# A change to a kernel

A Trainium2 kernel in raw Bass. Each change is traced through the code before it is run; then its result is given, and at the end why.

## The inputs

From the reference program:

~~~python
kernel_name = 'mk_flamingo_gated_d2_seqx_r8_d456e7'
~~~

The reference program's inputs, by name, type and shape:

~~~text
x: float32 [16, 64, 512]
ctx_4096: float32 [16, 64, 512]
g_xattn: float32 [2]
g_ffn: float32 [2]
L0_xattn_Wq: float32 [64, 64]
L0_xattn_bq: float32 [64]
L0_xattn_Wk: float32 [64, 64]
L0_xattn_bk: float32 [64]
L0_xattn_Wv: float32 [64, 64]
L0_xattn_bv: float32 [64]
L0_ffn_gate: float32 [8, 16]
L0_ffn_kernel: float32 [512, 512]
L0_ffn_bias: float32 [512]
L0_ffn_lora_A: float32 [16, 32, 512]
L0_ffn_lora_B: float32 [16, 512, 32]
L0_ffn_lora_A_shared: float32 [32, 512]
L0_ffn_lora_B_shared: float32 [512, 32]
L1_xattn_Wq: float32 [64, 64]
L1_xattn_bq: float32 [64]
L1_xattn_Wk: float32 [64, 64]
L1_xattn_bk: float32 [64]
L1_xattn_Wv: float32 [64, 64]
L1_xattn_bv: float32 [64]
L1_xattn_Wo: float32 [64, 64]
L1_xattn_bo: float32 [64]
L1_ffn_quantized_weights: int8 [512, 512]
L1_ffn_scale_values: float32 [4096, 1]
L1_ffn_bias: float32 [512]
~~~

## The kernel

This version passes the check below. Parts that the changes do not touch are left out, as marked.

~~~python
from contextlib import ExitStack
import concourse.bass as bass
from concourse import mybir
F32 = mybir.dt.float32
F32R = mybir.dt.float32r
I8 = mybir.dt.int8
I32 = mybir.dt.int32
ALU = mybir.AluOpType
ACT = mybir.ActivationFunctionType
AX = mybir.AxisListType
P = 128
C = 64
T = 512
NB = 16
PAIRS = NB * C // P
KC = T // P
H = 8
E = T // H
# ... lines 19 to 21 left out
Q1 = C + 1
def flamingo_two_layers(nc, a, out):
    with ExitStack() as ctx:
        def sb(name, shape, dt=F32):
            return ctx.enter_context(nc.sbuf_tensor(name, shape, dt))
        def ps(name, shape):
            return ctx.enter_context(nc.psum_tensor(name, shape, F32))
        def sem(name):
            return ctx.enter_context(nc.semaphore(name))
        scores = [ps("scores0", [P, 2, T]), ps("scores1", [P, 2, T])]
        bank_a = ps("bank_a", [P, T])
        bank_b = ps("bank_b", [P, T])
        gen = ps("gen", [P, 2, T])
        g6, g7 = gen[:, 0, :], gen[:, 1, :]
        ident = sb("ident", [P, P])
# ... lines 37 to 39 left out
        tg = sb("tg", [P, 4])
        GX0, GX1, GF0, GF1 = range(4)
        wq_twice = sb("wq_twice", [C, 2, C])
        wk_bk = sb("wk_bk", [C, Q1])
        bq0 = sb("bq0", [C, 1])
        m_hi = sb("m_hi", [P, Q1], F32R)
        m_lo = sb("m_lo", [C, Q1], F32R)
        qk_bias = sb("qk_bias", [Q1, 1])
# ... lines 48 to 54 stand in the diff
        bo_col = sb("bo_col", [P, 1])
        kern = sb("kern", [P, KC, T])
        kern_hi = sb("kern_hi", [P, KC, T], F32R)
# ... lines 58 to 62 left out
        gate_t = sb("gate_t", [NL, PAIRS])
        sel_a = sb("sel_a", [NL, KC, 4, R])
        sel_b = sb("sel_b", [NL, NL, PAIRS])
        gate_p = sb("gate_p", [P, 5 * PAIRS])
        eq_r = sb("eq_r", [P, R])
        eq_o = sb("eq_o", [P, PAIRS])
        mix_a = sb("mix_a", [P, KC * PAIRS, R])
        mix_b = sb("mix_b", [P, PAIRS, PAIRS])
# ... lines 71 to 74 left out
        low_b = sb("low_b", [Q1, PAIRS, T])
# ... lines 76 to 82 left out
        x_ln = sb("x_ln", [P, T])
        x_res = sb("x_res", [P, T])
        ctx2 = sb("ctx2", [P, 2, T])
        ca = sb("ca", [Q1, 2, T], F32R)
        cb = sb("cb", [P, 2, T], F32R)
        qa = sb("qa", [Q1, 2, T], F32R)
        qb = sb("qb", [P, 2, T], F32R)
        neg_max = sb("neg_max", [P, 2, KC])
        prob = sb("prob", [P, 2, KC, T])
# ... lines 92 to 99 stand in the diff
        var_eps = [sb(f"var_eps{i}", [P, 1]) for i in range(4)]
        rstd = [sb(f"rstd{i}", [P, 1]) for i in range(4)]
        norm = [sb(f"norm{i}", [P, T]) for i in range(4)]
        ctx1 = sb("ctx1", [P, T])
        xt_hi = sb("xt_hi", [P, KC, P], F32R)
        xt_lo = sb("xt_lo", [P, KC, P], F32R)
        low = sb("low", [Q1, P])
        x2 = sb("x2", [P, T])
        k1t = sb("k1t", [P, KC, P])
        q1t = sb("q1t", [P, KC, P])
        v1 = sb("v1", [P, T])
        head_max = sb("head_max", [P, H])
        shifted = sb("shifted", [P, H, E])
        prob1 = sb("prob1", [P, H, E])
        head_sum = sb("head_sum", [P, H])
        head_rec = sb("head_rec", [P, H])
        prob1t = sb("prob1t", [P, H, E])
        heads = sb("heads", [P, T])
        x3 = sb("x3", [P, T])
        x3b = sb("x3b", [P, T])
        yt_hi = sb("yt_hi", [P, KC, P], F32R)
        yt_lo = sb("yt_lo", [P, KC, P], F32R)
        x4 = sb("x4", [P, T])
# ... lines 123 to 135 left out
        row_bias_done = sem("row_bias_done")
# ... lines 137 to 155 left out
        x_ln_in = sem("x_ln_in")
        x_res_in = sem("x_res_in")
        ctx2_in = sem("ctx2_in")
        ctx1_in = sem("ctx1_in")
        stored = sem("stored")
# ... lines 161 to 164 left out
        ln_done = [sem(f"ln_done{i}") for i in range(4)]
        ca_done = sem("ca_done")
        cb_hi_done = sem("cb_hi_done")
# ... lines 168 to 174 stand in the diff
        row_done = sem("row_done")
        tr_ready = sem("tr_ready")
        exp_done = sem("exp_done")
        half_done = sem("half_done")
        sum_done = sem("sum_done")
        v0_ready = sem("v0_ready")
# ... lines 181 to 186 stand in the diff
        k1_ready = sem("k1_ready")
        k1_done = sem("k1_done")
        v1_ready = sem("v1_ready")
        v1_done = sem("v1_done")
        xt_ready = sem("xt_ready")
        xt_hi_done = sem("xt_hi_done")
        xt_lo_done = sem("xt_lo_done")
        low_a_done = sem("low_a_done")
        low_ready = sem("low_ready")
        low_done = sem("low_done")
# ... lines 197 to 204 left out
        hsum_done = sem("hsum_done")
        hrec_done = sem("hrec_done")
        pt_ready = sem("pt_ready")
        pt_done = sem("pt_done")
        o1_ready = sem("o1_ready")
        heads_done = sem("heads_done")
        wo_ready = sem("wo_ready")
        x3_done = sem("x3_done")
        x3b_done = sem("x3b_done")
        yt_ready = sem("yt_ready")
        yt_hi_done = sem("yt_hi_done")
# ... lines 216 to 222 stand in the diff
        def rows_of(dram, p):
            return dram[bass.ds(p * P, P), :]
        def whole(ap):
            return ap.rearrange("p a b -> p (a b)")
        block = ctx.enter_context(nc.Block())
        def passed(eng):
            eng.sem_inc(waits_passed, 1)
        def run(eng, before, step):
# ... lines 231 to 255 stand in the diff
                sp.dma_start(lora_a[:], a["L0_ffn_lora_A"].rearrange("(c n) r i -> (n r) c i", n=4)).then_inc(w_lora, 16)
                sp.dma_start(lora_b[:], a["L0_ffn_lora_B"].rearrange("n (a o) r -> (n a) o r", a=PAIRS)).then_inc(w_lora, 16)
                sp.dma_start(share_a[:], a["L0_ffn_lora_A_shared"]).then_inc(w_lora, 16)
                sp.dma_start(share_b[:], a["L0_ffn_lora_B_shared"].rearrange("(k p) r -> p k r", p=P)).then_inc(w_lora, 16)
                sp.dma_start(gate_t[:], a["L0_ffn_gate"].rearrange("b n -> n b"), allow_slow_non_contiguous=True).then_inc(w_lora, 16)
                sp.dma_start(low_b[C:Q1], a["L0_ffn_bias"].unsqueeze(0).unsqueeze(0).broadcast_to([1, PAIRS, T])).then_inc(w_lora, 16)
# ... lines 262 to 290 stand in the diff
            def before():
                def load(dst, src):
                    act.dma_start(dst, src).then_inc(w_small, 16)
                for k in range(2):
                    load(wq_twice[:, k, :], a["L0_xattn_Wq"])
                load(wk_bk[:, 0:C], a["L0_xattn_Wk"])
                load(wk_bk[:, C:Q1], a["L0_xattn_bk"].unsqueeze(1))
                load(bq0[:], a["L0_xattn_bq"].unsqueeze(1))
                load(gates[:, 0:2], a["g_xattn"].partition_broadcast(P))
                load(gates[:, 2:4], a["g_ffn"].partition_broadcast(P))
                for n, name in ((V0, "L0_xattn_Wv"), (WQ, "L1_xattn_Wq"), (WK, "L1_xattn_Wk"),
# ... lines 302 to 311 stand in the diff
            def prepare_ffn0():
                act.wait_ge(w_ffn0, 16 * KC)
                nc.scalar.activation(kern_hi[:], kern[:], ACT.Copy).then_inc(kern_hi_done, 1)
                for k in range(KC):
                    act.wait_ge(ae_ready, k + 1)
                    nc.scalar.activation(ae_hi[:, :, k, :], gen[:, k % 2, 0:PAIRS * R].rearrange("p (b r) -> p b r", b=PAIRS),
                                         ACT.Copy).then_inc(ae_hi_done, 1)
                act.wait_ge(sh_ready, 1)
                nc.scalar.activation(low_a_hi[:, :, R:2 * R], g6[:, 0:P].rearrange("p (k r) -> p k r", k=KC),
                                     ACT.Copy).then_inc(ae_hi_done, 1)
            def prepare_ffn1():
# ... lines 323 to 359 stand in the diff
                    act.wait_ge(pt_ready, t)
                    pt = gen[0:E].rearrange("e g (h d) -> e (g h) d", d=P)
# ... lines 362 to 367 stand in the diff
            run(act, before, step)
        @block.tensor
        def _(pe):
            mm = nc.tensor.matmul
            def before():
                pe.wait_ge(w_small, 16 * N_SMALL)
                mm(bank_a[:, 0:Q1], whole(wq_twice[:]), wk_bk[:], start=True, stop=True).then_inc(m_ready, 1)
                mm(bank_b[0:Q1, 0:1], wk_bk[:], bq0[:], start=True, stop=True).then_inc(m_ready, 1)
                pe.wait_ge(pool_const, 1)
                pe.wait_ge(dve_const, 1)
                for n in range(5):
                    last = nc.tensor.transpose(scores[0][:, n // 4, (n % 4) * P:(n % 4) * P + P], diag[:, n, :], ident[:])
                last.then_inc(diag_ready, 1)
            def prepare_ffn0():
                pe.wait_ge(w_lora, 16 * N_LORA)
# ... lines 383 to 386 left out
                mm(g6[:, KC * PAIRS:5 * PAIRS], whole(sel_b[:]), gate_t[:], start=True, stop=True).then_inc(gate_ready, 1)
# ... lines 388 to 420 left out
            def make_qk(t):
                pe.wait_ge(cb_lo_done, t + 1)
                pe.wait_ge(ca_done, t + 1)
# ... lines 424 to 427 left out
                for b in range(2):
                    to = (bank_a, bank_b)[b][0:Q1, :]
                    mm(to, m_hi[:], cb[:, b, :], start=True, stop=False)
                    mm(to, m_lo[:], ca[0:C, b, :], start=False, stop=True).then_inc(qk_ready, 1)
            def natural(t, b, g):
                pe.wait_ge(qa_done, t * 2 + (b + 1))
                if b == 0 and g == 0 and isinstance(t, int) and t == 0:
                    pe.wait_ge(diag_done, 5)
                elif b == 0 and not (isinstance(t, int) and t == 0):
# ... lines 437 to 439 left out
                for j in range(2):
                    c = 2 * g + j
                    last = mm(scores[g][:, j, :], qa[:, b, c * P:c * P + P], ca[:, b, :], start=True, stop=True)
                last.then_inc(nat_ready, 1)
# ... lines 444 to 450 stand in the diff
                    last = nc.tensor.transpose(bank_b[0:1, c * P:c * P + P], neg_max[:, b, c:c + 1], ident[:])
# ... lines 452 to 458 stand in the diff
                    pe.wait_ge(exp_done, t * 4 + (g + 1))
                for j in range(2):
                    c = 2 * g + j
                    mm(scores[g][:, j, :], ca[:, b, c * P:c * P + P], qa[:, b, :], start=True, stop=False)
                    last = mm(scores[g][:, j, :], cb[:, b, c * P:c * P + P], qb[:, b, :], start=False, stop=True)
# ... lines 464 to 470 stand in the diff
                last.then_inc(v0_ready, 1)
            def numerator(t):
                pe.wait_ge(v0_done, t + 1)
                for c in range(KC):
                    if c % 2 == 0:
                        pe.wait_ge(exp_done, t * 4 + (3 + c // 2))
                    for b in range(2):
                        last = mm(bank_a[C * b:C * b + C, :], v0[:, c, C * b:C * b + C], prob[:, b, c, :],
                                  start=(c == 0), stop=(c == KC - 1))
                last.then_inc(num_ready, 1)
            def denominator(t):
                pe.wait_ge(sum_done, t * 2 + 2)
                for b in range(2):
                    last = mm(bank_b[C * b:C * b + C, :], ones[:], prob_sum[:, b, :], start=True, stop=True)
                last.then_inc(den_ready, 1)
            def make_k1(t):
# ... lines 487 to 506 stand in the diff
                pe.wait_ge(low_a_done, t * 2)
# ... lines 508 to 527 stand in the diff
                if Cc:
                    pe.wait_ge(x4_done, t - 1)
                else:
                    pe.wait_ge(low_done, t)
                passed(pe)
                for h in range(H):
                    rows = slice(E * (h % 2), E * (h % 2) + E)
                    for b in range(2):
                        cols = slice(C * b, C * b + C)
                        last = mm(gen[cols, h % 2, (h // 2) * E:(h // 2) * E + E], q1t[rows, h // 2, cols],
                                  k1t[rows, h // 2, cols], start=True, stop=True)
                last.then_inc(s1_ready, 1)
            def turn_probs(t):
                pe.wait_ge(p1_done, t)
                passed(pe)
                for n in range(H):
                    last = nc.tensor.transpose(gen[0:E, n // 4, (n % 4) * P:(n % 4) * P + P], prob1[:, n, :], ident[:])
                last.then_inc(pt_ready, 1)
            def head_values(t):
                pe.wait_ge(pt_done, t * 2)
                passed(pe)
                for h in range(H):
                    n = (h % 2) * (H // 2) + h // 2
                    for b in range(2):
                        rows = slice(C * b, C * b + C)
                        last = mm(g6[rows, h * E:h * E + E], prob1t[rows, n, :], v1[rows, h * E:h * E + E],
                                  start=True, stop=True)
# ... lines 555 to 575 stand in the diff
                    project(t)
                if A:
                    make_qk(t)
                if B:
                    make_v1(t)
                if A:
                    natural(t, 0, 0)
                    natural(t, 0, 1)
                if B:
                    turn_x(t, Cc)
                    low_rank(t)
                if A:
# ... lines 588 to 615 left out
                if B:
                    head_values(t)
                if isinstance(t, int) and t == 0:
                    prepare_ffn0()
                    prepare_ffn1()
            run(pe, before, step)
        @block.vector
        def _(dve):
# ... lines 624 to 628 left out
                v.bn_aggr(mean_var[i][:], stats[i][:]).then_inc(mv_done[i], 1)
            def ln_apply(i, src, count):
# ... lines 631 to 636 stand in the diff
                v.memset(ca[C:Q1].bitcast(F32), 1.0)
                v.memset(low[C:Q1, :], 1.0).then_inc(dve_const, 1)
                dve.wait_ge(m_ready, 1)
                v.tensor_copy(m_hi[:], bank_a[:, 0:Q1]).then_inc(m_hi_done, 1)
                dve.wait_ge(m_ready, 2)
                v.tensor_copy(qk_bias[:], bank_b[0:Q1, 0:1]).then_inc(m_done, 1)
                dve.wait_ge(m_hi_done, 1)
                v.tensor_tensor(m_lo[:], bank_a[0:C, 0:Q1], m_hi[0:C, :].bitcast(F32), ALU.subtract).then_inc(m_done, 2)
                dve.wait_ge(tg_done, 1)
                dve.wait_ge(diag_ready, 1)
                for n in range(5):
                    src = scores[0][:, n // 4, (n % 4) * P:(n % 4) * P + P]
                    if n in (V0, WO):
                        v.tensor_scalar(diag_t[:, n, :], src, tg[:, (GX0 if n == V0 else GX1):][:, 0:1], None,
# ... lines 651 to 657 stand in the diff
                dve.wait_ge(pool_const, 2)
                v.tensor_reduce(eq_r[:], ident[:].rearrange("p (q r) -> p r q", q=4), AX.X, ALU.add).then_inc(gate_done, 1)
                v.tensor_reduce(eq_o[:], ident[:].rearrange("p (n o) -> p o n", n=NL), AX.X, ALU.add).then_inc(gate_done, 1)
                dve.wait_ge(gate_ready, 1)
                v.tensor_copy(gate_p[:], g6[:, 0:5 * PAIRS]).then_inc(gate_done, 1)
                dve.wait_ge(gate_done, 3)
                v.tensor_tensor(mix_a[:], gate_p[:, 0:KC * PAIRS].unsqueeze(2).broadcast_to([P, KC * PAIRS, R]),
                                eq_r[:].unsqueeze(1).broadcast_to([P, KC * PAIRS, R]), ALU.mult).then_inc(mix_done, 1)
                v.tensor_tensor(mix_b[:], gate_p[:, KC * PAIRS:].unsqueeze(2).broadcast_to([P, PAIRS, PAIRS]),
                                eq_o[:].unsqueeze(1).broadcast_to([P, PAIRS, PAIRS]), ALU.mult).then_inc(mix_done, 1)
                for k in range(KC):
                    dve.wait_ge(ae_hi_done, k + 1)
                    v.tensor_tensor(ae_lo[:, :, k, :], gen[:, k % 2, 0:PAIRS * R].rearrange("p (b r) -> p b r", b=PAIRS),
                                    ae_hi[:, :, k, :].bitcast(F32), ALU.subtract).then_inc(ae_lo_done, 1)
                dve.wait_ge(ae_hi_done, KC + 1)
                v.tensor_tensor(low_a_lo[:, :, R:2 * R], g6[:, 0:P].rearrange("p (k r) -> p k r", k=KC),
                                low_a_hi[:, :, R:2 * R].bitcast(F32), ALU.subtract).then_inc(ae_lo_done, 1)
                dve.wait_ge(sh_ready, 2)
                v.tensor_copy(share_bt[R:2 * R, :], g7[0:R, :]).then_inc(sh_done, 1)
                dve.wait_ge(sh_done, 1)
                v.tensor_copy(low_b[R:2 * R], share_bt[R:2 * R, :].unsqueeze(1).broadcast_to([R, PAIRS, T])).then_inc(low_b_done, 1)
# ... lines 679 to 683 left out
                v.tensor_tensor(kern_lo[:], kern[:], kern_hi[:].bitcast(F32), ALU.subtract).then_inc(kern_lo_done, 1)
            def prepare_ffn1():
                dve.wait_ge(w_ffn1, 16 * N_FFN1)
                dve.wait_ge(kern_lo_done, 1)
                for k in range(KC):
                    v.tensor_tensor(kern[:, k, :].rearrange("p (j i) -> p j i", i=QB_),
                                    q8[:, k, :].rearrange("p (j i) -> p j i", i=QB_),
                                    q_scale[:, k, :].unsqueeze(2).broadcast_to([P, T // QB_, QB_]), ALU.mult).then_inc(w1_deq, 1)
                v.tensor_scalar(b1_row[:], b1_row[:], tg[:, GF1:GF1 + 1], None, ALU.mult).then_inc(b1_done, 1)
                for k in range(KC):
                    dve.wait_ge(w1_hi_done, k + 1)
                    v.tensor_tensor(w1_lo[:, k, :], gen[:, k % 2, :], w1_hi[:, k, :].bitcast(F32),
                                    ALU.subtract).then_inc(w1_lo_done, 1)
            def maximum(t, b, g):
                dve.wait_ge(nat_ready, t * 4 + (2 * b + g + 1))
                v.tensor_reduce(neg_max[:, b, 2 * g:2 * g + 2], scores[g][:], AX.X, ALU.max,
                                negate=True).then_inc(max_done, 1)
# ... lines 701 to 725 stand in the diff
                if A:
# ... lines 727 to 741 stand in the diff
                    ln_stats(0, x_ln, t + 1)
                    maximum(t, 1, 0)
                    shift_row(t, 0)
# ... lines 745 to 777 stand in the diff
                    v.tensor_reduce(head_max[:].rearrange("p (g h) -> p g h", g=2), s1, AX.X, ALU.max).then_inc(hmax_done, 1)
                    dve.wait_ge(hmax_done, t)
# ... lines 780 to 805 stand in the diff
            run(dve, before, step)
        @block.gpsimd
        def _(pool):
            g = nc.gpsimd
            def ln_rstd(i, count):
                pool.wait_ge(mv_done[i], count)
                passed(pool)
                g.tensor_scalar(var_eps[i][:], mean_var[i][:, 1:2], EPS, 1.0, ALU.add, ALU.mult).then_inc(eps_done[i], 1)
                pool.wait_ge(eps_done[i], count)
                g.tensor_tensor(rstd[i][:], var_eps[i][:], neg_half[:], ALU.pow).then_inc(rstd_done[i], 1)
            def before():
                g.memset(neg_half[:], -0.5)
                g.memset(ones[:], 1.0)
                g.memset(low_a_hi[:, :, 2 * R:].bitcast(F32), 0.0)
                g.memset(low_a_lo[:, :, 2 * R:].bitcast(F32), 0.0)
                g.memset(sel_a[:], 0.0).then_inc(pool_zero, 1)
                g.memset(sel_b[:], 0.0).then_inc(pool_zero, 1)
                g.memset(ident[:], 0.0).then_inc(pool_zero, 1)
                pool.wait_ge(pool_zero, 3)
                g.affine_select(out=ident[:], in_=ident[:], compare_op=ALU.not_equal, fill=1.0, base=0,
                                pattern=[[-1, P]], channel_multiplier=1).then_inc(pool_const, 1)
                g.affine_select(out=sel_a[:], in_=sel_a[:], compare_op=ALU.not_equal, fill=1.0, base=0,
# ... lines 828 to 834 stand in the diff
                    ln_rstd(3, t - 1)
                if B:
                    if isinstance(t, int) and t == 1:
                        pool.wait_ge(ae_lo_done, 5)
                        pool.wait_ge(ae_hi_done, 5)
                    else:
                        pool.wait_ge(low_ready, t - 1)
                    for full, part in ((ae_hi, low_a_hi), (ae_lo, low_a_lo)):
                        g.tensor_copy(part[:, :, 0:R],
                                      full[:].rearrange("p b k r -> p (b k r)")[:, bass.ds((t - 1) * KC * R, KC * R)]
                                      .rearrange("p (k r) -> p k r", k=KC).bitcast(F32)).then_inc(low_a_done, 1)
                if Cc:
                    pool.wait_ge(x3_done, t - 1)
                    if isinstance(t, int) is False or t == 2:
                        pool.wait_ge(b1_done, 1)
                    g.tensor_tensor(x3b[:], x3[:], b1_row[:], ALU.add).then_inc(x3b_done, 1)
                if A:
                    ln_rstd(0, t + 1)
                if B:
                    ln_rstd(2, t)
                if A:
                    for b in range(2):
                        for k in range(2):
                            pool.wait_ge(exp_done, t * 4 + (2 * b + k + 1))
                            g.tensor_tensor(half[:, b, k, :], prob[:, b, 2 * k, :], prob[:, b, 2 * k + 1, :],
                                            ALU.add).then_inc(half_done, 1)
                        pool.wait_ge(half_done, t * 4 + (2 * b + 2))
                        g.tensor_tensor(prob_sum[:, b, :], half[:, b, 0, :], half[:, b, 1, :], ALU.add).then_inc(sum_done, 1)
# ... lines 863 to 885 left out
~~~

## The check

Each version is built for the chip and then run in the instruction-level simulator with its race detector on. The run must end, and the outputs must be finite and agree with the reference within bounds. A version can fail by a data race, a semaphore race, a deadlock, NaN or inf, wrong values, a read of memory that it has not written, or a refusal by the build. The simulator fills memory that was never written with NaN and refuses most reads of bytes that still belong to an earlier tile. The race detector takes semaphore waits and drains, with what follows from them, as order. Queue order serves between TensorE's matmuls and transposes, except in the row-tile case below; on another engine it does not order a compute instruction's write after an earlier compute instruction's read, whatever the distance. It also counts as data races, when nothing orders them, two engines on one PSUM bank and 32-partition quadrant, reads included; two matmuls from different row tiles of one tiling mode into one bank and quadrant; and two Pool instructions in which different Q7 cores both read or both write the same 16 partitions, the cores being counted from each operand's start partition. A wait on an engine's compute instruction covers its earlier compute instructions. Most reads of SBUF or PSUM bytes last written under another tensor's name are refused, padding included.

## Change 1, to the kernel above

~~~diff
--- before.py
+++ after.py
@@ -48,7 +48,7 @@
         diag = sb("diag", [P, 5, P])
         diag_t = sb("diag_t", [P, 5, P])
         V0, WQ, WK, WV, WO = range(5)
-        bv0_row = sb("bv0_row", [P, 2, C])
+        bv0_col = sb("bv0_col", [P, 1])
         bq1_row = sb("bq1_row", [P, 2, C])
         bk1_row = sb("bk1_row", [P, 2, C])
         bv1_col = sb("bv1_col", [P, 1])
@@ -92,8 +92,9 @@
         half = sb("half", [P, 2, 2, T])
         prob_sum = sb("prob_sum", [P, 2, T])
         v0 = sb("v0", [P, KC, P])
+        den_ln = sb("den_ln", [P, T])
         recip = sb("recip", [P, T])
-        att = sb("att", [P, T])
+        att = den_ln
         x1 = sb("x1", [P, T])
         stats = [sb(f"stats{i}", [P, 6]) for i in range(4)]
         mean_var = [sb(f"mean_var{i}", [P, 2]) for i in range(4)]
@@ -168,7 +169,8 @@
         cb_lo_done = sem("cb_lo_done")
         qk_ready = sem("qk_ready")
         qa_done = sem("qa_done")
-        qb_done = sem("qb_done")
+        qb_hi_done = sem("qb_hi_done")
+        qb_lo_done = sem("qb_lo_done")
         nat_ready = sem("nat_ready")
         max_done = sem("max_done")
         row_ready = sem("row_ready")
@@ -181,6 +183,7 @@
         v0_done = sem("v0_done")
         num_ready = sem("num_ready")
         den_ready = sem("den_ready")
+        den_ln_done = sem("den_ln_done")
         recip_done = sem("recip_done")
         att_done = sem("att_done")
         x1_done = sem("x1_done")
@@ -216,7 +219,7 @@
         yt_lo_done = sem("yt_lo_done")
         f1_ready = sem("f1_ready")
         x4_done = sem("x4_done")
-        N_SMALL, N_LORA, N_FFN1 = 20, 6, 3
+        N_SMALL, N_LORA, N_FFN1 = 21, 6, 3
         x_rows = a["x"].rearrange("b c t -> (b c) t")
         c_rows = a["ctx_4096"].rearrange("b c t -> (b c) t")
         o_rows = out.rearrange("b c t -> (b c) t")
@@ -231,25 +234,21 @@
             before()
             step(0, True, False, False)
             step(1, True, True, False)
-            with eng.Fori(2, PAIRS) as t:
+            with eng.Fori(2, PAIRS - 1) as t:
                 step(t, True, True, True)
+            step(PAIRS - 1, True, True, True, last=True)
             step(PAIRS, False, True, True)
             step(PAIRS + 1, False, False, True)
         @block.sync
         def _(sp):
-            def load_pair(p, first=False):
-                if not first:
-                    sp.wait_ge(cb_lo_done, p)
-                    sp.wait_ge(ca_done, p)
+            def load_ctx2(p):
                 for k in range(2):
                     sp.dma_start(ctx2[C * k:C * k + C],
                                  rows_of(c_rows, p).rearrange("(b c) t -> c b t", b=2)).then_inc(ctx2_in, 16)
-                if not first:
-                    sp.wait_ge(ln_done[0], p)
-                sp.dma_start(x_ln[:], rows_of(x_rows, p)).then_inc(x_ln_in, 16)
             def before():
                 sp.sem_inc(stored, 16)
-                load_pair(0, first=True)
+                load_ctx2(0)
+                sp.dma_start(x_ln[:], rows_of(x_rows, 0)).then_inc(x_ln_in, 16)
                 sp.dma_start(x_res[:], rows_of(x_rows, 0)).then_inc(x_res_in, 16)
                 for c in range(KC):
                     sp.dma_start(kern[:, c, :], a["L0_ffn_kernel"][c * P:c * P + P, :]).then_inc(w_ffn0, 16)
@@ -262,29 +261,26 @@
                 sp.dma_start(q_words[:], a["L1_ffn_quantized_weights"].rearrange("(k p) i -> p k i", p=P)).then_inc(w_ffn1, 16)
                 sp.dma_start(q_scale[:], a["L1_ffn_scale_values"].rearrange("(k p j) u -> p k (j u)", p=P, k=KC)).then_inc(w_ffn1, 16)
                 sp.dma_start(b1_row[:], a["L1_ffn_bias"].partition_broadcast(P)).then_inc(w_ffn1, 16)
-            def step(t, A, B, Cc):
-                if Cc:
-                    sp.wait_ge(x4_done, t - 1)
-                    sp.dma_start(rows_of(o_rows, t - 2), x4[:]).then_inc(stored, 16)
-            def loads(t, A, B, last=False):
-                if A:
-                    if not (isinstance(t, int) and t == 0):
+            def step(t, A, B, Cc, last=False):
+                if A and not last:
+                    sp.wait_ge(cb_lo_done, t + 1)
+                    sp.wait_ge(ca_done, t + 1)
+                    sp.wait_ge(cb_hi_done, t + 1)
+                    load_ctx2(t + 1)
+                if A:
+                    if B:
                         sp.wait_ge(v1_ready, t)
                     sp.dma_start(ctx1[:], rows_of(c_rows, t)).then_inc(ctx1_in, 16)
                 if A and not last:
-                    load_pair(t + 1)
+                    sp.wait_ge(ln_done[0], t + 1)
+                    sp.dma_start(x_ln[:], rows_of(x_rows, t + 1)).then_inc(x_ln_in, 16)
+                if Cc:
+                    sp.wait_ge(x4_done, t - 1)
+                    sp.dma_start(rows_of(o_rows, t - 2), x4[:]).then_inc(stored, 16)
+                if A and not last:
                     sp.wait_ge(x1_done, t + 1)
                     sp.dma_start(x_res[:], rows_of(x_rows, t + 1)).then_inc(x_res_in, 16)
-            before()
-            loads(0, True, False)
-            loads(1, True, True)
-            with sp.Fori(2, PAIRS - 1) as t:
-                loads(t, True, True)
-                step(t, True, True, True)
-            loads(PAIRS - 1, True, True, last=True)
-            step(PAIRS - 1, True, True, True)
-            step(PAIRS, False, True, True)
-            step(PAIRS + 1, False, False, True)
+            run(sp, before, step)
             sp.wait_ge(stored, 16 * (PAIRS + 1))
         @block.scalar
         def _(act):
@@ -302,10 +298,13 @@
                                 (WV, "L1_xattn_Wv"), (WO, "L1_xattn_Wo")):
                     load(diag[0:C, n, 0:C], a[name])
                     load(diag[C:P, n, C:P], a[name])
-                for dst, name in ((bv0_row, "L0_xattn_bv"), (bq1_row, "L1_xattn_bq"), (bk1_row, "L1_xattn_bk")):
+                for k in range(2):
+                    load(bv0_col[C * k:C * k + C, :], a["L0_xattn_bv"].unsqueeze(1))
+                for dst, name in ((bq1_row, "L1_xattn_bq"), (bk1_row, "L1_xattn_bk")):
                     load(dst[:], a[name].unsqueeze(0).unsqueeze(0).broadcast_to([P, 2, C]))
                 act.wait_ge(w_small, 16 * N_SMALL)
                 nc.scalar.activation(tg[:], gates[:], ACT.Tanh).then_inc(tg_done, 1)
+                split_ctx(0)
                 for dst, name in ((bv1_col, "L1_xattn_bv"), (bo_col, "L1_xattn_bo")):
                     for k in range(2):
                         act.dma_start(dst[C * k:C * k + C, :], a[name].unsqueeze(1)).then_inc(w_small, 16)
@@ -323,37 +322,47 @@
                 for k in range(KC):
                     act.wait_ge(w1_ready, k + 1)
                     nc.scalar.activation(w1_hi[:, k, :], gen[:, k % 2, :], ACT.Copy).then_inc(w1_hi_done, 1)
+            def split_ctx(p):
+                act.wait_ge(ctx2_in, p * 32 + 32)
+                if not (isinstance(p, int) and p == 0):
+                    act.wait_ge(tr_ready, p * 4)
+                nc.scalar.activation(cb[:], ctx2[:], ACT.Copy).then_inc(cb_hi_done, 1)
+                nc.scalar.activation(ca[0:C], ctx2[0:C], ACT.Copy).then_inc(ca_done, 1)
             def exponentials(t, b, g):
                 act.wait_ge(tr_ready, t * 4 + (2 * b + g + 1))
                 nc.scalar.activation(prob[:, b, 2 * g:2 * g + 2, :], scores[g][:], ACT.Exp).then_inc(exp_done, 1)
-            def step(t, A, B, Cc):
-                if A:
-                    act.wait_ge(ctx2_in, t * 32 + 32)
-                    if not (isinstance(t, int) and t == 0):
-                        act.wait_ge(tr_ready, t * 4)
-                    nc.scalar.activation(ca[0:C], ctx2[0:C], ACT.Copy).then_inc(ca_done, 1)
+            def step(t, A, B, Cc, last=False):
+                if A:
                     for b in range(2):
                         act.wait_ge(qk_ready, t * 2 + (b + 1))
                         if isinstance(t, int) and t == 0:
                             act.wait_ge(m_done, 2)
                         nc.scalar.activation(qa[:, b, :], (bank_a, bank_b)[b][0:Q1, :], ACT.Identity,
                                              bias=qk_bias[:]).then_inc(qa_done, 1)
+                    for b in range(2):
+                        act.wait_ge(qa_done, t * 2 + (b + 1))
+                        nc.scalar.activation(qb[C:P, b, :], qa[0:C, b, :].bitcast(F32), ACT.Copy).then_inc(qb_hi_done, 1)
                 if isinstance(t, int) and t == 0:
                     act.wait_ge(w_small, 16 * (N_SMALL + 4))
                 if B:
                     act.wait_ge(v1_ready, t)
-                    nc.scalar.activation(v1[:], g6, ACT.Identity, bias=bv1_col[:]).then_inc(v1_done, 1)
+                    nc.scalar.activation(v1[:], g7, ACT.Identity, bias=bv1_col[:]).then_inc(v1_done, 1)
                     act.wait_ge(xt_ready, t)
-                    nc.scalar.activation(whole(xt_hi[:]), g7, ACT.Copy).then_inc(xt_hi_done, 1)
+                    nc.scalar.activation(whole(xt_hi[:]), g6, ACT.Copy).then_inc(xt_hi_done, 1)
                     act.wait_ge(low_ready, t)
-                    nc.scalar.activation(low[0:C, :], g6[0:C, 0:P], ACT.Copy).then_inc(low_done, 1)
+                    nc.scalar.activation(low[0:C, :], g7[0:C, 0:P], ACT.Copy).then_inc(low_done, 1)
                 if Cc:
                     act.wait_ge(yt_ready, t - 1)
-                    nc.scalar.activation(whole(yt_hi[:]), g6, ACT.Copy).then_inc(yt_hi_done, 1)
+                    nc.scalar.activation(whole(yt_hi[:]), g7, ACT.Copy).then_inc(yt_hi_done, 1)
                 if A:
                     for b in range(2):
                         for g in range(2):
+                            if b == 0 and g == 1:
+                                act.wait_ge(v0_ready, t + 1)
+                                nc.scalar.activation(whole(v0[:]), bank_a[:], ACT.Copy).then_inc(v0_done, 1)
                             exponentials(t, b, g)
+                    if not last:
+                        split_ctx(t + 1)
                 if B:
                     act.wait_ge(shift_done, t)
                     nc.scalar.activation(prob1[:], shifted[:], ACT.Exp, scale=float(E) ** -0.5).then_inc(p1_done, 1)
@@ -362,6 +371,11 @@
                     for b in range(2):
                         nc.scalar.activation(prob1t[C * b:C * b + C], pt[:, :, C * b:C * b + C],
                                              ACT.Copy).then_inc(pt_done, 1)
+                if A:
+                    act.wait_ge(den_ready, t + 1)
+                    nc.scalar.activation(den_ln[:], bank_b[:], ACT.Ln).then_inc(den_ln_done, 1)
+                    act.wait_ge(den_ln_done, t + 1)
+                    nc.scalar.activation(recip[:], den_ln[:], ACT.Exp, scale=-1.0).then_inc(recip_done, 1)
                 if isinstance(t, int) and t == 0:
                     prepare_ffn0()
                     prepare_ffn1()
@@ -444,7 +458,7 @@
             def max_rows(t, b):
                 pe.wait_ge(max_done, t * 4 + (2 * b + 2))
                 if b == 0:
-                    pe.wait_ge(qb_done, t * 4 + 4)
+                    pe.wait_ge(qb_lo_done, t * 2 + 2)
                 else:
                     pe.wait_ge(row_done, t * 2 + 1)
                 for c in range(KC):
@@ -452,7 +466,8 @@
                 last.then_inc(row_ready, 1)
             def transposed(t, b, g):
                 pe.wait_ge(row_done, t * 2 + (b + 1))
-                pe.wait_ge(qb_done, t * 4 + (2 * b + 2))
+                pe.wait_ge(qb_lo_done, t * 2 + (b + 1))
+                pe.wait_ge(qb_hi_done, t * 2 + (b + 1))
                 if b == 0:
                     pe.wait_ge(max_done, t * 4 + (g + 3))
                 else:
@@ -464,7 +479,7 @@
                 last.then_inc(tr_ready, 1)
             def make_v0(t):
                 pe.wait_ge(ln_done[0], t + 1)
-                pe.wait_ge(qb_done, t * 4 + 2)
+                pe.wait_ge(qb_lo_done, t * 2 + 1)
                 for c in range(KC):
                     last = mm(bank_a[:, c * P:c * P + P], norm[0][:, c * P:c * P + P], diag_t[:, V0, :],
                               start=True, stop=True)
@@ -487,20 +502,18 @@
                 pe.wait_ge(ctx1_in, t * 16)
                 if isinstance(t, int) and t == 1:
                     pe.wait_ge(w1_lo_done, KC)
-                else:
-                    pe.wait_ge(heads_done, t - 1)
-                for c in range(KC):
-                    last = mm(g6[:, c * P:c * P + P], ctx1[:, c * P:c * P + P], diag_t[:, WK, :], start=True, stop=True)
+                for c in range(KC):
+                    last = mm(g7[:, c * P:c * P + P], ctx1[:, c * P:c * P + P], diag_t[:, WK, :], start=True, stop=True)
                 last.then_inc(k1_ready, 1)
             def make_v1(t):
                 pe.wait_ge(k1_done, t)
-                mm(g6, diag_t[:, WV, :], ctx1[:], start=True, stop=True).then_inc(v1_ready, 1)
+                mm(g7, diag_t[:, WV, :], ctx1[:], start=True, stop=True).then_inc(v1_ready, 1)
             def turn_x(t, Cc):
                 pe.wait_ge(ln_done[1], t)
                 if Cc:
                     pe.wait_ge(x3_done, t - 1)
                 for c in range(KC):
-                    last = nc.tensor.transpose(g7[:, c * P:c * P + P], norm[1][:, c * P:c * P + P], ident[:])
+                    last = nc.tensor.transpose(g6[:, c * P:c * P + P], norm[1][:, c * P:c * P + P], ident[:])
                 last.then_inc(xt_ready, 1)
             def low_rank(t):
                 pe.wait_ge(v1_done, t)
@@ -508,20 +521,20 @@
                 pe.wait_ge(xt_lo_done, t)
                 for c in range(KC):
                     for n, (w, x) in enumerate(((low_a_hi, xt_hi), (low_a_lo, xt_hi), (low_a_hi, xt_lo))):
-                        last = mm(g6[0:Q1 + 1, 0:P], w[:, c, :], x[:, c, :], start=(c == 0 and n == 0),
+                        last = mm(g7[0:Q1 + 1, 0:P], w[:, c, :], x[:, c, :], start=(c == 0 and n == 0),
                                   stop=(c == KC - 1 and n == 2))
                 last.then_inc(low_ready, 1)
             def ffn0(t):
                 for c in range(KC):
                     for n, (x, w) in enumerate(((xt_hi, kern_hi), (xt_hi, kern_lo), (xt_lo, kern_hi))):
-                        mm(g7, x[:, c, :], w[:, c, :], start=(c == 0 and n == 0), stop=False)
+                        mm(g6, x[:, c, :], w[:, c, :], start=(c == 0 and n == 0), stop=False)
                 pe.wait_ge(low_done, t)
-                mm(g7, low[:], low_b[:].rearrange("r b o -> r (b o)")[:, bass.ds((t - 1) * T, T)],
+                mm(g6, low[:], low_b[:].rearrange("r b o -> r (b o)")[:, bass.ds((t - 1) * T, T)],
                    start=False, stop=True).then_inc(f0_ready, 1)
             def make_q1(t):
                 pe.wait_ge(ln_done[2], t)
                 for c in range(KC):
-                    last = mm(g7[:, c * P:c * P + P], norm[2][:, c * P:c * P + P], diag_t[:, WQ, :], start=True, stop=True)
+                    last = mm(g6[:, c * P:c * P + P], norm[2][:, c * P:c * P + P], diag_t[:, WQ, :], start=True, stop=True)
                 last.then_inc(q1_ready, 1)
             def head_scores(t, Cc):
                 pe.wait_ge(q1_done, t)
@@ -555,21 +568,21 @@
                 last.then_inc(o1_ready, 1)
             def project(t):
                 pe.wait_ge(heads_done, t - 1)
-                mm(g7, diag_t[:, WO, :], heads[:], start=True, stop=True).then_inc(wo_ready, 1)
+                mm(g6, diag_t[:, WO, :], heads[:], start=True, stop=True).then_inc(wo_ready, 1)
             def turn_y(t, B):
                 pe.wait_ge(ln_done[3], t - 1)
                 if B:
                     pe.wait_ge(low_done, t)
                 for c in range(KC):
-                    last = nc.tensor.transpose(g6[:, c * P:c * P + P], norm[3][:, c * P:c * P + P], ident[:])
+                    last = nc.tensor.transpose(g7[:, c * P:c * P + P], norm[3][:, c * P:c * P + P], ident[:])
                 last.then_inc(yt_ready, 1)
             def ffn1(t):
                 pe.wait_ge(yt_lo_done, t - 1)
                 for c in range(KC):
                     for n, (x, w) in enumerate(((yt_hi, w1_hi), (yt_hi, w1_lo), (yt_lo, w1_hi))):
-                        last = mm(g6, x[:, c, :], w[:, c, :], start=(c == 0 and n == 0), stop=(c == KC - 1 and n == 2))
+                        last = mm(g7, x[:, c, :], w[:, c, :], start=(c == 0 and n == 0), stop=(c == KC - 1 and n == 2))
                 last.then_inc(f1_ready, 1)
-            def step(t, A, B, Cc):
+            def step(t, A, B, Cc, last=False):
                 if B:
                     make_k1(t)
                 if Cc:
@@ -631,6 +644,9 @@
                 dve.wait_ge(rstd_done[i], count)
                 v.tensor_scalar(norm[i][:], src[:], mean_var[i][:, 0:1], rstd[i][:], ALU.subtract,
                                 ALU.mult).then_inc(ln_done[i], 1)
+            def split_ctx_low(p):
+                dve.wait_ge(cb_hi_done, p + 1)
+                v.tensor_tensor(cb[C:P], ctx2[C:P], cb[C:P].bitcast(F32), ALU.subtract).then_inc(cb_lo_done, 1)
             def before():
                 v.memset(diag[0:C, :, C:P], 0.0)
                 v.memset(diag[C:P, :, 0:C], 0.0)
@@ -651,7 +667,8 @@
                                         ALU.mult).then_inc(diag_done, 1)
                     else:
                         v.tensor_copy(diag_t[:, n, :], src).then_inc(diag_done, 1)
-                v.tensor_scalar(bv0_row[:], bv0_row[:], tg[:, GX0:GX0 + 1], None, ALU.mult).then_inc(row_bias_done, 1)
+                v.tensor_scalar(bv0_col[:], bv0_col[:], tg[:, GX0:GX0 + 1], None, ALU.mult).then_inc(row_bias_done, 1)
+                split_ctx_low(0)
             def prepare_ffn0():
                 dve.wait_ge(w_small, 16 * (N_SMALL + 4))
                 v.tensor_scalar(bo_col[:], bo_col[:], tg[:, GX1:GX1 + 1], None, ALU.mult).then_inc(row_bias_done, 1)
@@ -701,25 +718,25 @@
             def shift_row(t, b):
                 dve.wait_ge(row_ready, t * 2 + (b + 1))
                 v.tensor_tensor(qa[C:Q1, b, :], bank_b[0:1, :], qa[C:Q1, b, :].bitcast(F32), ALU.add).then_inc(row_done, 1)
-            def step(t, A, B, Cc):
+            def step(t, A, B, Cc, last=False):
                 if B:
                     dve.wait_ge(x1_done, t)
                     ln_stats(1, x1, t)
-                if A:
-                    dve.wait_ge(ctx2_in, t * 32 + 32)
-                    if not (isinstance(t, int) and t == 0):
-                        dve.wait_ge(tr_ready, t * 4)
-                    v.tensor_copy(cb[:], ctx2[:]).then_inc(cb_hi_done, 1)
-                    dve.wait_ge(cb_hi_done, t + 1)
-                    v.tensor_tensor(cb[C:P], ctx2[C:P], cb[C:P].bitcast(F32), ALU.subtract).then_inc(cb_lo_done, 1)
+                if Cc:
+                    dve.wait_ge(hrec_done, t - 1)
+                    dve.wait_ge(o1_ready, t - 1)
+                    v.tensor_tensor(heads[:].rearrange("p (h g e) -> p h g e", g=2, e=E),
+                                    g6.rearrange("p (h g e) -> p h g e", g=2, e=E),
+                                    head_rec[:].rearrange("p (g h) -> p h g", g=2).unsqueeze(3).broadcast_to([P, H // 2, 2, E]),
+                                    ALU.mult).then_inc(heads_done, 1)
                 if B:
                     ln_apply(1, x1, t)
                     dve.wait_ge(k1_ready, t)
-                    v.tensor_tensor(k1t[:], g6.rearrange("p (k m) -> p k m", k=KC),
+                    v.tensor_tensor(k1t[:], g7.rearrange("p (k m) -> p k m", k=KC),
                                     whole(bk1_row[:]).unsqueeze(1).broadcast_to([P, KC, P]), ALU.add).then_inc(k1_done, 1)
                 if Cc:
                     dve.wait_ge(wo_ready, t - 1)
-                    v.scalar_tensor_tensor(out=x3[:], in0=g7, scalar=bo_col[:], in1=x2[:], op0=ALU.add,
+                    v.scalar_tensor_tensor(out=x3[:], in0=g6, scalar=bo_col[:], in1=x2[:], op0=ALU.add,
                                            op1=ALU.add).then_inc(x3_done, 1)
                     dve.wait_ge(x3_done, t - 1)
                     ln_stats(3, x3, t - 1)
@@ -727,15 +744,14 @@
                     for b in range(2):
                         dve.wait_ge(qa_done, t * 2 + (b + 1))
                         v.scalar_tensor_tensor(out=qb[0:C, b, :], in0=(bank_a, bank_b)[b][0:C, :], scalar=qk_bias[0:C, :],
-                                               in1=qa[0:C, b, :].bitcast(F32), op0=ALU.add, op1=ALU.subtract).then_inc(qb_done, 1)
-                        v.tensor_copy(qb[C:P, b, :], qa[0:C, b, :].bitcast(F32)).then_inc(qb_done, 1)
+                                               in1=qa[0:C, b, :].bitcast(F32), op0=ALU.add, op1=ALU.subtract).then_inc(qb_lo_done, 1)
                 if Cc:
                     ln_apply(3, x3, t - 1)
                 if A:
                     maximum(t, 0, 0)
                 if B:
                     dve.wait_ge(xt_hi_done, t)
-                    v.tensor_tensor(whole(xt_lo[:]), g7, whole(xt_hi[:]).bitcast(F32), ALU.subtract).then_inc(xt_lo_done, 1)
+                    v.tensor_tensor(whole(xt_lo[:]), g6, whole(xt_hi[:]).bitcast(F32), ALU.subtract).then_inc(xt_lo_done, 1)
                 if A:
                     maximum(t, 0, 1)
                     dve.wait_ge(x_ln_in, t * 16 + 16)
@@ -745,33 +761,27 @@
                     maximum(t, 1, 1)
                 if Cc:
                     dve.wait_ge(yt_hi_done, t - 1)
-                    v.tensor_tensor(whole(yt_lo[:]), g6, whole(yt_hi[:]).bitcast(F32), ALU.subtract).then_inc(yt_lo_done, 1)
+                    v.tensor_tensor(whole(yt_lo[:]), g7, whole(yt_hi[:]).bitcast(F32), ALU.subtract).then_inc(yt_lo_done, 1)
                 if A:
                     ln_apply(0, x_ln, t + 1)
                     shift_row(t, 1)
                 if B:
                     dve.wait_ge(f0_ready, t)
-                    v.scalar_tensor_tensor(out=x2[:], in0=g7, scalar=tg[:, GF0:GF0 + 1], in1=x1[:], op0=ALU.mult,
+                    v.scalar_tensor_tensor(out=x2[:], in0=g6, scalar=tg[:, GF0:GF0 + 1], in1=x1[:], op0=ALU.mult,
                                            op1=ALU.add).then_inc(x2_done, 1)
                     dve.wait_ge(x2_done, t)
                     ln_stats(2, x2, t)
-                if A:
-                    dve.wait_ge(v0_ready, t + 1)
-                    if isinstance(t, int) and t == 0:
-                        dve.wait_ge(row_bias_done, 1)
-                    v.tensor_tensor(v0[:], bank_a[:].rearrange("p (k m) -> p k m", k=KC),
-                                    whole(bv0_row[:]).unsqueeze(1).broadcast_to([P, KC, P]), ALU.add).then_inc(v0_done, 1)
                 if B:
                     ln_apply(2, x2, t)
                 if Cc:
                     dve.wait_ge(f1_ready, t - 1)
                     dve.wait_ge(x3b_done, t - 1)
                     dve.wait_ge(stored, t * 16 - 16)
-                    v.scalar_tensor_tensor(out=x4[:], in0=g6, scalar=tg[:, GF1:GF1 + 1], in1=x3b[:], op0=ALU.mult,
+                    v.scalar_tensor_tensor(out=x4[:], in0=g7, scalar=tg[:, GF1:GF1 + 1], in1=x3b[:], op0=ALU.mult,
                                            op1=ALU.add).then_inc(x4_done, 1)
                 if B:
                     dve.wait_ge(q1_ready, t)
-                    v.tensor_tensor(q1t[:], g7.rearrange("p (k m) -> p k m", k=KC),
+                    v.tensor_tensor(q1t[:], g6.rearrange("p (k m) -> p k m", k=KC),
                                     whole(bq1_row[:]).unsqueeze(1).broadcast_to([P, KC, P]), ALU.add).then_inc(q1_done, 1)
                     dve.wait_ge(s1_ready, t)
                     s1 = gen[:, :, 0:H // 2 * E].rearrange("p g (h e) -> p g h e", e=E)
@@ -780,26 +790,23 @@
                     v.tensor_tensor(shifted[:].rearrange("p (g h) e -> p g h e", g=2), s1,
                                     head_max[:].rearrange("p (g h) -> p g h", g=2).unsqueeze(3).broadcast_to([P, 2, H // 2, E]),
                                     ALU.subtract).then_inc(shift_done, 1)
+                if A and not last:
+                    split_ctx_low(t + 1)
+                if B:
                     dve.wait_ge(p1_done, t)
                     v.tensor_reduce(head_sum[:], prob1[:], AX.X, ALU.add).then_inc(hsum_done, 1)
                     dve.wait_ge(hsum_done, t)
                     v.reciprocal(head_rec[:], head_sum[:]).then_inc(hrec_done, 1)
                 if A:
-                    dve.wait_ge(den_ready, t + 1)
-                    v.reciprocal(recip[:], bank_b[:]).then_inc(recip_done, 1)
                     dve.wait_ge(recip_done, t + 1)
                     dve.wait_ge(num_ready, t + 1)
                     v.tensor_tensor(att[:], bank_a[:], recip[:], ALU.mult).then_inc(att_done, 1)
                     dve.wait_ge(att_done, t + 1)
                     dve.wait_ge(x_res_in, t * 16 + 16)
-                    v.tensor_tensor(x1[:], att[:], x_res[:], ALU.add).then_inc(x1_done, 1)
-                if B:
-                    dve.wait_ge(o1_ready, t)
-                    dve.wait_ge(hrec_done, t)
-                    v.tensor_tensor(heads[:].rearrange("p (h g e) -> p h g e", g=2, e=E),
-                                    g6.rearrange("p (h g e) -> p h g e", g=2, e=E),
-                                    head_rec[:].rearrange("p (g h) -> p h g", g=2).unsqueeze(3).broadcast_to([P, H // 2, 2, E]),
-                                    ALU.mult).then_inc(heads_done, 1)
+                    if isinstance(t, int) and t == 0:
+                        dve.wait_ge(row_bias_done, 1)
+                    v.scalar_tensor_tensor(out=x1[:], in0=att[:], scalar=bv0_col[:], in1=x_res[:], op0=ALU.add,
+                                           op1=ALU.add).then_inc(x1_done, 1)
                 if isinstance(t, int) and t == 0:
                     prepare_ffn0()
                     prepare_ffn1()
@@ -828,7 +835,7 @@
                                 pattern=[[-4, KC], [-1, 4], [0, R]], channel_multiplier=1)
                 g.affine_select(out=sel_b[:], in_=sel_b[:], compare_op=ALU.not_equal, fill=1.0, base=0,
                                 pattern=[[-1, NL], [0, PAIRS]], channel_multiplier=1).then_inc(pool_const, 1)
-            def step(t, A, B, Cc):
+            def step(t, A, B, Cc, last=False):
                 if B:
                     ln_rstd(1, t)
                 if Cc:
~~~

### Trace

1. Hunks in order.
- Tensors: `bv0_row` becomes `bv0_col` [P,1]. `den_ln` [P,T] is added, and `att` becomes an alias of it.
- Semaphores: `qb_done` splits into `qb_hi_done` and `qb_lo_done`. `den_ln_done` is new. `N_SMALL` goes from 20 to 21.
- `run`: the loop covers 2 to PAIRS-2, and step PAIRS-1 is peeled with `last=True`. SP now uses `run` and loads ctx2, ctx1, x_ln, output store, x_res in that order.
- Scalar: `split_ctx` (cb, ca), the upper half of qb, the v0 copy, and Ln/Exp for the reciprocal. g6 and g7 trade roles.
- Tensor: waits are renamed, `make_k1` loses `heads_done`, and k1, v1, low, y, ffn1 go to g7 while x, ffn0, q1, project go to g6.
- Vector: `split_ctx_low`; `heads` moves to the next step; the v0 bias goes into x1; the den reciprocal is gone.
- Pool: a signature only.

2. Counts. PAIRS = 16*64/128 = 8, so the steps are 0, 1, 2..6, 7 (last), 8, 9. Small loads: 2+1+1+1+2+10 = 17, plus two for `bv0_col`, plus bq1 and bk1, giving 21. This agrees with `N_SMALL`. The later four give N_SMALL+4, and they are issued only after scalar's wait for 21*16, so no waiter for 21 can be met by them.

3. Can ctx2 be overwritten too early? At step 0 SP waits `cb_lo_done`, `ca_done` and `cb_hi_done` at 1, then loads pair 1. Those three cover every reader of pair 0. Scalar's `split_ctx(1)` waits `ctx2_in` 64, the full count for both DMAs of each pair. At step 7 no ctx2 is loaded, and both splits are skipped by `not last`.

4. cb and ca against the matmuls. `split_ctx(p)` waits `tr_ready` p*4, which is the end of `transposed(p-1,1,1)`, the last reader of both. The vector subtraction waits `cb_hi_done` p+1 and is in place on partitions 64 to 127. Its inputs share a start quadrant, which the Trainium skill's VectorE page asks of two SBUF inputs. `make_qk` waits `cb_lo_done` and `ca_done` at t+1, so both tensors are complete. ca[C:Q1] comes from the memset behind `dve_const`.

5. Does moving the split remove an order that the old `x1_done` wait supplied? The old cb copy followed x1 of the previous pair. Now the `cb_lo_done` wait in `make_qk(t)` no longer follows x1, so it does not order bank_a, read by att, or bank_b, read by Ln. Lines 424 to 427 lie there and are left out. If they wait on `att_done` or `recip_done`, Ln is covered, because Exp waits `den_ln_done` first. The printed lines do not show that wait either way.

6. qb halves. Scalar writes qb[C:P] after `qa_done`; vector writes qb[0:C]. `transposed` waits both at t*2+b+1. `max_rows(t,0)` writes bank_b and waits `qb_lo_done` t*2+2, the last read of bank_b there. `make_v0` waits t*2+1 before writing bank_a. The next qa write is behind `tr_ready`, which is behind `qb_hi_done`. Counts of 2 per step hold in every trip.

7. g6/g7, trip t=3. `make_k1(3)` writes g7. The last g7 readers are scalar's prob1t copies of step 2, and `head_values(2)` waited `pt_done` 4 on the same queue. Vector's score reads precede `shift_done`, hence `p1_done`, which `turn_probs` waited. Meanwhile `heads` reads g6, a different bank. `project(3)` waits `heads_done` 2 before g6. `turn_x` waits `x3_done` 2, `make_v1` waits `k1_done` 3, `low_rank` waits `v1_done` and `xt_lo_done`.

8. The rest of that trip: `ffn0` follows `xt_lo_done` on g6; `turn_y` waits `low_done` 3 on g7; `ffn1` waits `yt_lo_done`; `make_q1` waits `ln_done[2]`, which follows x2's g6 read; `head_scores` waits `q1_done` and `x4_done`, so both banks are free. At t=1 `w1_lo_done` KC covers the preparation, and the `else` arm's `low_done` covers g7. At t=9 `turn_y` follows `head_values(8)`.

9. `heads` delayed: does `head_rec` survive? At step t it waits `hrec_done` and `o1_ready` at t-1. The next `v.reciprocal(head_rec[:]...)` comes after a wait on `p1_done` t, which follows `shift_done` t, a later vector instruction than `heads`. That orders the overwrite. Steps 2 to 9 give the eight products, and `project` asks for 1 to 8.

10. Reciprocal. The denominator is a sum of exponentials less their row maximum, so it lies near 1 to 512; Ln is finite and Exp with scale -1 inverts it. The ScalarE page gives exp and ln errors of modest ULP size. Ln writes `den_ln`, Exp waits `den_ln_done`, att overwrites it after `recip_done`. The next Ln waits `den_ready`, which chains through exp and `max_done` to vector instructions after x1's read. The alias is one tensor, so no foreign name appears.

11. Bias. The rows of bank_a are C*b + channel, and `bv0_col` holds the bias twice, scaled by tg[:, GX0]. Since the weights sum to 1, adding it after division is the same value. `row_bias_done` 1 is waited at step 0.

12. Scalar's new blocking points. `split_ctx(t+1)` stands before prob1; its ctx2 load needs only step t-1's vector work and SP's end of t-1 (`x1_done` t). `den_ready` stands after pt, so `head_values` is not held by it. `v0_ready` stands between exp(0,0) and exp(0,1), while `transposed(t,1,1)` waits the latter. Were `make_v0` placed behind that on the tensor queue, both would stop. The placement is in the left-out 588 to 615. `make_v0` needs `ln_done[0]`, which vector reaches after maximum(1,1) and shift_row(0), neither needing exp(0,1), so an earlier place is feasible.

13. SP order: the x_ln load waits `ln_done[0]`, the store waits `x4_done`, x_res waits `x1_done`; vector reaches them in that order, and `stored` t*16-16 refers to the preceding step's store. No cycle. `passed` is unchanged in printed lines.

14. Weighing: no printed line shows a fault. What remains is the hidden wait before `make_qk` and the hidden place of `make_v0`. The riskiest new access is `make_k1` writing g7 without `heads_done`; `head_values`' `pe.wait_ge(pt_done, t * 2)` closes it. The forecast is a pass.

Verdict before the run: it passes the check (chance of passing: 76 in 100).

### Result

The version passed the check.

## Why change 1 passed

A near version failed with a data race:

~~~text
RaceCondition: Single-core race (core 0)
READ(head_rec) without proper synchronization with prior op WRITE(head_rec) which is DVE instruction #313, but this READ is only synchronized with DVE instructions through #312.
Prior Instruction I-1757 : DVE Reciprocal wait:S[hsum_done]>=8 out=[dt.float32@head_rec_set:[[8, 128], [1, 8]]] in=[dt.float32@head_sum_set:[[8, 128], [1, 8]]]  update:S[hrec_done]++1
Current Instruction I-1759 : DVE TensorTensor wait:S[o1_ready]>=8 out=[dt.float32@heads_set:[[512, 128], [1, 512]]] in=[dt.float32@gen_set:[[1024, 128], [1, 512]], dt.float32@head_rec_set:[[8, 128], [1, 4], [4, 2], [0, 64]]] op=AluOpType.mult  update:S[heads_done]++1
~~~

From that version to this one:

~~~diff
--- before.py
+++ after.py
@@ -724,4 +724,5 @@
                     ln_stats(1, x1, t)
                 if Cc:
+                    dve.wait_ge(hrec_done, t - 1)
                     dve.wait_ge(o1_ready, t - 1)
                     v.tensor_tensor(heads[:].rearrange("p (h g e) -> p h g e", g=2, e=E),
~~~

The easiest place to break was `heads`, moved from the end of one step to the start of the next. Vector writes `head_rec` with `v.reciprocal(head_rec[:], head_sum[:])` and reads it again on the same engine. `dve.wait_ge(hrec_done, t - 1)` orders that read after the write.

Removing only that line gave the near version's race. I-1757, the Reciprocal with wait `hsum_done>=8`, is DVE instruction #313. I-1759, the `heads` TensorTensor with wait `o1_ready>=8`, was synchronized only through #312. As `o1_ready` is waited at t - 1 = 8, this is step 9.

In steps 3 to 8 the near version is covered by the `x1_done` wait that opens a step with B, since x1 is a later vector instruction than the reciprocal. Step 2 has that wait too. Step 8 has no A and step 9 has no B, so nothing covers the last product. `o1_ready` reaches back through prob1, not through the reciprocal.

The rule comes from the message, and the check's text says a wait on an engine's compute instruction covers its earlier compute instructions. The VectorE page agrees that queue order and the DRAIN do not make a same-engine read-after-write safe; its measured cases are other operands. Staleness here on a chip: not run. In the passing kernel `dve.wait_ge(hrec_done, t)` stood before `heads`.

The trace in hindsight. The forecast was right. Step 9 decided it by stating that `heads` "waits `hrec_done` and `o1_ready` at t-1", but it argued the overwrite and did not single out step 9, where that wait is the sole cover. Step 14 ranked `make_k1` riskiest instead.

Step 10 is false: "gives exp and ln errors of modest ULP size"; the page gives ULP figures for exp, none for ln. Step 12 is false: "needs only step t-1's vector work and SP's end"; the load also waits scalar's `ca_done` and `cb_hi_done` at t+1.

Steps 5 and 12 rested on left-out lines: the waits in `make_qk` and the place of `make_v0`. The pass settles both for the simulator, and the Ln/Exp reciprocal's accuracy for this check's inputs.

To carry over. When a same-engine consumer moves into the next step of a pipelined loop, check its producer's wait in the drain steps, where the waits of the skipped stages no longer cover it by chance.
